# A change to a kernel

A Trainium2 kernel in raw Bass. Each change is traced through the code before it is run; then its result is given, and at the end why.

## The inputs

From the reference program:

~~~python
kernel_name = 'mk_flamingo_gated_d1_seqx_r4_583c89'
~~~

The reference program's inputs, by name, type and shape:

~~~text
x: float32 [16, 128, 1024]
ctx_4096: float32 [16, 128, 1024]
g_xattn: float32 [1]
g_ffn: float32 [1]
L0_xattn_Wq: float32 [512, 128]
L0_xattn_Wk: float32 [512, 128]
L0_xattn_Wv: float32 [512, 128]
L0_xattn_Wo: float32 [128, 512]
L0_xattn_bo: float32 [128]
L0_xattn_g: float32 [1, 128, 1]
L0_ffn_A: float32 [64, 16, 1024]
L0_ffn_B: float32 [64, 1024, 16]
L0_ffn_Wr: float32 [64, 1024]
~~~

## The kernel

This version passes the check below. Parts that the changes do not touch are left out, as marked.

~~~python
import concourse.bass as bass
from concourse import mybir
from contextlib import ExitStack
import math
def flamingo_layer(nc, x, ctx, g_xattn, g_ffn, Wq, Wk, Wv, Wo, bo, g, A, B, Wr, x2_dram, out):
    f32 = mybir.dt.float32
    f32r = mybir.dt.float32r
    i32 = mybir.dt.int32
    ALU = mybir.AluOpType
    ACT = mybir.ActivationFunctionType
    AX = mybir.AxisListType
    NB, C, N = x.shape
    HD = Wq.shape[0]
    DH = 64
    P = 128
    H = HD // DH
    CH = HD // P
    BK = N // P
    HF = N // 512
    E, R = A.shape[0], A.shape[1]
    KR = E * R
    LN_EPS = 1e-5
    MIN_SS = 1e-24
    MAGIC = 1597463007
    NEWTON = 3
    NCH = 2 + 3 * NEWTON
    NEG = -3.0e38
    def started(b):
        return not (isinstance(b, int) and b == 0)
    def wait_apart(eng, turns, *waits):
        for sem, value in waits:
# ... lines 32 to 47 left out
    def three_pass(psum, whi, wlo, mhi, mlo, start, stop):
        nc.tensor.matmul(psum, whi, mhi, start=start, stop=False)
        nc.tensor.matmul(psum, wlo, mhi, start=False, stop=False)
        return nc.tensor.matmul(psum, whi, mlo, start=False, stop=stop)
    outer = ExitStack()
    with outer:
        def const(name, shape, dt=f32):
            return outer.enter_context(nc.sbuf_tensor(name, shape, dt))
        def osem(name):
            return outer.enter_context(nc.semaphore(name))
        ident = const("ident", [P, P])
        ident_r = const("ident_r", [P, P], f32r)
        gates = const("gates", [P, 2])
        ps = outer.enter_context(nc.psum_tensor("ps", [P, 8, 512], f32))
        psK = ps[:, 0:2, :]
        psQ = ps[:, 2:4, :]
        psT = ps[:, 4:6, :]
        psX = ps[:, 6:8, :]
        with ExitStack() as ph:
            def sb(name, shape, dt=f32):
                return ph.enter_context(nc.sbuf_tensor(name, shape, dt))
            def sem(name):
                return ph.enter_context(nc.semaphore(name))
# ... lines 71 to 102 left out
            bn = sb("bn", [P, HF, 6])
# ... lines 104 to 117 left out
                sem("stats_step"), sem("var_step"), sem("nbias_done"), sem("xn_done"))
# ... lines 119 to 140 left out
            def _(sp):
                def load(dst, src, b, s):
                    sp.dma_start(dst, src[bass.ds(b, 1)].rearrange("o p n -> (o p) n")).then_inc(s, 16)
                load(ctx_in[:, :], ctx, 0, ctx_loaded)
                load(x_in[:, :], x, 0, x_loaded)
                load(x_res[:, :], x, 0, xres_loaded)
                sp.wait_ge(xn_done, 1)
                load(x_in[:, :], x, 1, x_loaded)
                def body(b, head, tail, late, ahead):
                    if late:
                        wait_apart(sp, sp_turns, (x2_done, b - 1))
                        sp.dma_start(x2_dram[bass.ds(b - 2, 1)].rearrange("o p n -> (o p) n"),
                                     x2[:, :]).then_inc(x2_stored, 16)
                        if tail:
                            load(x_res[:, :], x, b - 1, xres_loaded)
                    if ahead:
                        wait_apart(sp, sp_turns, (c_T, 2 * b + 2))
                        wait_apart(sp, sp_turns, (ctx_lo, b + 1))
                        load(ctx_in[:, :], ctx, b + 1, ctx_loaded)
# ... lines 160 to 191 left out
                def normalise(b, p):
                    pool.wait_ge(q_rec, 4 * b + p + 1)
                    v = qe[:, p % 2, :].rearrange("p (h d) -> p h d", d=DH)
                    w = qrec[:, p % 2, :].unsqueeze(2).broadcast_to([P, 2 * H, DH])
                    nc.gpsimd.tensor_tensor(v, v, w, ALU.mult).then_inc(q_norm, 1)
# ... lines 197 to 352 left out
            def _(dve):
# ... lines 354 to 356 left out
                NS = HF + 2
                def stats(b):
                    dve.wait_ge(x_loaded, 16 * (b + 1))
                    for h in range(HF):
                        nc.vector.bn_stats(bn[:, h, :], x_in[:, 512 * h:512 * h + 512]).then_inc(stats_step, 1)
                    wait_apart(dve, dve_turns, (stats_step, NS * b + HF), *([(nbias_done, b)] if started(b) else []))
                    nc.vector.bn_aggr(mv[:, :], bn[:, :, :].rearrange("p a b -> p (a b)")).then_inc(stats_step, 1)
                    dve.wait_ge(stats_step, NS * b + HF + 1)
                    nc.vector.tensor_scalar(var[:, :], mv[:, 1:2], LN_EPS, None, ALU.add).then_inc(stats_step, 1)
# ... lines 366 to 442 left out
                def gated(b, h):
                    dve.wait_ge(rn_mm, 2 * b + h + 1)
                    v = slice(512 * h, 512 * h + 512)
                    nc.vector.scalar_tensor_tensor(usb[:, v], osb[:, v], gcol[:, 0:1], psT[:, h, :],
                                                   ALU.mult, ALU.mult).then_inc(u_done, 1)
# ... lines 448 to 728 left out
        ffn_phase(nc, outer, ident, ident_r, gates, ps, started, wait_apart, rsqrt_step, three_pass, A, B, Wr, x2_dram, out)
def ffn_phase(nc, outer, ident, ident_r, gates, ps, started, wait_apart, rsqrt_step, three_pass, A, B, Wr, x2_dram, out):
    f32 = mybir.dt.float32
    f32r = mybir.dt.float32r
    ALU = mybir.AluOpType
    ACT = mybir.ActivationFunctionType
    AX = mybir.AxisListType
    NB, T, D = out.shape
    E, R = A.shape[0], A.shape[1]
    KR = E * R
    P = 128
    DC = D // P
    KC = KR // P
    EC = E // KC
    SCALING = 32.0 / R
    LN_EPS = 1e-5
    NEWTON, NCH = 3, 11
    NEG = -3.0e38
    ND = P // 16
    with ExitStack() as ph:
        def sb(name, shape, dt=f32):
            return ph.enter_context(nc.sbuf_tensor(name, shape, dt))
        def sem(name):
            return ph.enter_context(nc.semaphore(name))
        NSTG = 4
        stage = sb("stage", [P, NSTG, D])
        b_stage = sb("b_stage", [P, 2, D])
        wr_stage = sb("wr_stage", [E, D])
        aT = [sb("aT_hi", [P, DC, KR], f32r), sb("aT_lo", [P, DC, KR], f32r)]
        bT = [sb("bT_hi", [P, KC, D], f32r), sb("bT_lo", [P, KC, D], f32r)]
        wrT = [sb("wrT_hi", [P, DC, E], f32r), sb("wrT_lo", [P, DC, E], f32r)]
        gf = sb("gf", [P, 1])
        x2b = sb("x2b", [P, 2, D])
        y = sb("y", [P, D])
        yT = [sb("yT_hi", [P, DC, T], f32r), sb("yT_lo", [P, DC, T], f32r)]
        hg = sb("hg", [P, KR])
        hT = [sb("hT_hi", [P, KC, T], f32r), sb("hT_lo", [P, KC, T], f32r)]
        res = sb("res", [P, 2, D])
        bn = sb("bn2", [P, 2, 6])
        mv = sb("mv2", [P, 2])
        s1, y1, t1 = sb("s1", [P, 1]), sb("y1", [P, 1]), sb("t1", [P, 1])
        nb1 = sb("nb1", [P, 1])
# ... lines 771 to 780 left out
        st_loaded = [sem(f"st_loaded{n}") for n in range(NSTG)]
        wr_loaded = sem("wr_loaded")
        w_T, w_hi, w_lo, gf_done = sem("w2_T"), sem("w2_hi"), sem("w2_lo"), sem("gf_done")
        b_ready = sem("b_ready")
        x2_loaded = [sem("x2_loaded0"), sem("x2_loaded1")]
        out_stored = [sem("out_stored0"), sem("out_stored1")]
        stats_step, newton_step, nb_done, y_done = (
            sem("stats2_step"), sem("newton2_step"), sem("nb2_done"), sem("y_done"))
        y_T, y_hi, y_lo = sem("y_T"), sem("y_hi"), sem("y_lo")
        sc_mm, top_step, sc_exp = sem("sc_mm"), sem("top_step"), sem("sc_exp")
        h_mm, hg_done, h_T, h_hi, h_lo = (
            sem("h_mm"), sem("hg_done"), sem("h_T"), sem("h_hi"), sem("h_lo"))
        f_mm, res_done = sem("f_mm"), sem("res_done")
        psH, psF, psT, psS = ps[:, 0:2, :], ps[:, 2:4, :], ps[:, 4:6, :], ps[:, 6, 0:E]
        TB = 8
        TOP = 11
        a_rows = A.rearrange("(k e) r d -> k (e r) d", e=EC)
        b_rows = B.rearrange("(k e) (p d) r -> k p e (d r)", e=EC, d=ND)
        tasks = [("a", k) for k in range(KC)] + [("b", k) for k in range(KC)]
        block = ph.enter_context(nc.Block())
        @block.sync
        def _(sp):
            sp.dma_start(wr_stage[:, :], Wr).then_inc(wr_loaded, 16)
            for t, (kind, k) in enumerate(tasks):
                if t >= NSTG and tasks[t - NSTG][0] == "a":
                    sp.wait_ge(w_T, 2 * (t - NSTG) + 2)
                elif t >= NSTG:
                    sp.wait_ge(b_ready, tasks[t - NSTG][1] + 1)
                if kind == "a":
                    sp.dma_start(stage[:, t % NSTG, :], a_rows[k]).then_inc(st_loaded[t % NSTG], 16)
                else:
                    sp.dma_start(stage[:, t % NSTG, :].rearrange("p (e w) -> p e w", e=EC),
                                 b_rows[k]).then_inc(st_loaded[t % NSTG], 16)
            def load(b, half, value):
                sp.dma_start(x2b[:, half, :],
                             x2_dram[bass.ds(b, 1)].rearrange("o p n -> (o p) n")).then_inc(x2_loaded[half], 16)
            load(0, 0, 0)
            load(1, 1, 0)
            def pair(i, last):
                for half in range(2):
                    b = 2 * i + half
                    sp.wait_ge(res_done, 2 * b + 2)
                    sp.dma_start(out[bass.ds(b, 1)].rearrange("o p n -> (o p) n"),
                                 res[:, half, :]).then_inc(out_stored[half], 16)
                    if not last:
                        load(b + 2, half, 0)
            with sp.Fori(0, NB // 2 - 1) as i:
                pair(i, False)
            pair(NB // 2 - 1, True)
            for half in range(2):
                sp.wait_ge(out_stored[half], 16 * (NB // 2))
        def weight_part(part, kind, k, h, u):
            bank = ps[:, u % TB, :]
            if kind == "a":
                return (aT[part][:, 4 * h:4 * h + 4, k * P:k * P + P], bank.rearrange("p (n r) -> p n r", r=P))
            dst = bT[part][:, k, :].rearrange("p (q d) -> p q d", d=ND)[:, :, 4 * h:4 * h + 4]
            return dst, bank.rearrange("p (n q) -> p q n", q=P)
        @block.tensor
        def _(pe):
            for t, (kind, k) in enumerate(tasks):
                if kind == "a":
                    pe.wait_ge(st_loaded[t % NSTG], 16 * (t // NSTG + 1))
                else:
                    pe.wait_ge(b_ready, k + 1)
                for h in range(2):
                    u = 2 * t + h
                    if u >= TB:
                        pe.wait_ge(w_lo, u - TB + 1)
                    for n in range(4):
                        m = 4 * h + n
                        if kind == "a":
# ... lines 852 to 854 left out
                        last = nc.tensor.transpose(ps[:, u % TB, n * P:n * P + P], src, ident[:, :])
                    last.then_inc(w_T, 1)
            pe.wait_ge(wr_loaded, 16)
            u = 2 * len(tasks)
            pe.wait_ge(w_lo, u - TB + 1)
            for m in range(DC):
                last = nc.tensor.transpose(ps[:, u % TB, m * E:m * E + E], wr_stage[:, m * P:m * P + P],
                                           ident[0:E, 0:E])
            last.then_inc(w_T, 1)
            pe.wait_ge(w_lo, u + 1)
            def tr_y(b, before):
                pe.wait_ge(y_done, b + 1)
                for h in range(2):
                    if before is not None:
                        pe.wait_ge(h_lo, 2 * before + h + 1)
                    for n in range(4):
                        w = (4 * h + n) * P
                        last = nc.tensor.transpose(psT[:, h, n * P:n * P + P], y[:, w:w + P], ident[:, :])
                    last.then_inc(y_T, 1)
            def scores(b):
                pe.wait_ge(y_lo, 2 * b + 2)
                if started(b):
                    pe.wait_ge(top_step, TOP * (b - 1) + 1)
                for m in range(DC):
                    last = three_pass(psS, yT[0][:, m, :], yT[1][:, m, :], wrT[0][:, m, :], wrT[1][:, m, :],
                                      m == 0, m == DC - 1)
                last.then_inc(sc_mm, 1)
            def up(b, g):
                if started(b):
                    pe.wait_ge(hg_done, 2 * b - 2 + g + 1)
                v = slice(512 * g, 512 * g + 512)
                for m in range(DC):
                    last = three_pass(psH[:, g, :], yT[0][:, m, :], yT[1][:, m, :], aT[0][:, m, v], aT[1][:, m, v],
                                      m == 0, m == DC - 1)
                last.then_inc(h_mm, 1)
            def tr_h(b, g, nxt):
                pe.wait_ge(hg_done, 2 * b + g + 1)
                if nxt:
                    pe.wait_ge(y_lo, 2 * b + 2 + g + 1)
                elif not nxt:
                    pe.wait_ge(h_lo, 2 * b - 2 + g + 1)
                for n in range(4):
                    w = (4 * g + n) * P
                    last = nc.tensor.transpose(psT[:, g, n * P:n * P + P], hg[:, w:w + P], ident[:, :])
                last.then_inc(h_T, 1)
            def down(b, g):
                if started(b):
                    pe.wait_ge(res_done, 2 * b - 2 + g + 1)
                v = slice(512 * g, 512 * g + 512)
                for m in range(KC):
                    if g == 0 and m in (0, KC // 2):
                        pe.wait_ge(h_lo, 2 * b + 1 + m // (KC // 2))
                    last = three_pass(psF[:, g, :], hT[0][:, m, :], hT[1][:, m, :], bT[0][:, m, v], bT[1][:, m, v],
                                      m == 0, m == KC - 1)
                last.then_inc(f_mm, 1)
            tr_y(0, None)
            scores(0)
            def body(b, nxt):
                up(b, 0)
                up(b, 1)
                if nxt:
                    tr_y(b + 1, None if isinstance(b, int) and b == 0 else b - 1)
                tr_h(b, 0, nxt)
                tr_h(b, 1, nxt)
                if nxt:
                    scores(b + 1)
                down(b, 0)
                down(b, 1)
# ... lines 923 to 927 left out
        def _(act):
            nc.scalar.activation(gf[:, :], gates[:, 1:2], ACT.Copy, scale=SCALING).then_inc(gf_done, 1)
            for t, (kind, k) in enumerate(tasks):
                for h in range(2):
                    u = 2 * t + h
                    act.wait_ge(w_T, u + 1)
                    dst, src = weight_part(0, kind, k, h, u)
                    nc.scalar.activation(dst, src, ACT.Copy).then_inc(w_hi, 1)
            u = 2 * len(tasks)
            act.wait_ge(w_T, u + 1)
            nc.scalar.activation(wrT[0][:, :, :].rearrange("p a b -> p (a b)"), ps[:, u % TB, :],
                                 ACT.Copy).then_inc(w_hi, 1)
            def normalise(b, half):
                act.wait_ge(nb_done, b + 1)
                if started(b):
                    act.wait_ge(y_T, 2 * b)
                nc.scalar.activation(y[:, :], x2b[:, half, :], ACT.Identity, bias=nb1[:, 0:1],
                                     scale=y1[:, 0:1]).then_inc(y_done, 1)
            def hi_y(b):
                for h in range(2):
                    act.wait_ge(y_T, 2 * b + h + 1)
                    nc.scalar.activation(yT[0][:, 4 * h:4 * h + 4, :],
                                         psT[:, h, :].rearrange("p (n c) -> p n c", c=P),
                                         ACT.Copy).then_inc(y_hi, 1)
            def exp_scores(b):
                act.wait_ge(top_step, TOP * b + 3)
                nc.scalar.activation(ex[:, :], sc[:, :], ACT.Exp, bias=neg_top[:, 0:1]).then_inc(sc_exp, 1)
            def body(b, half, nxt):
                if nxt:
                    normalise(b + 1, 1 - half)
                    hi_y(b + 1)
                for g in range(2):
                    act.wait_ge(h_T, 2 * b + g + 1)
                    nc.scalar.activation(hT[0][:, 4 * g:4 * g + 4, :],
                                         psT[:, g, :].rearrange("p (n c) -> p n c", c=P),
                                         ACT.Copy).then_inc(h_hi, 1)
                if nxt:
                    exp_scores(b + 1)
            normalise(0, 0)
            hi_y(0)
            exp_scores(0)
            body(0, 0, True)
            with act.Fori(0, NB // 2 - 1) as i:
                body(2 * i + 1, 1, True)
                body(2 * i + 2, 0, True)
            body(NB - 1, 1, False)
        @block.vector
        def _(dve):
            def reorder(k):
                t = KC + k
                dve.wait_ge(st_loaded[t % NSTG], 16 * (t // NSTG + 1))
                if k >= 2:
                    dve.wait_ge(w_T, 2 * (t - 2) + 2)
                nc.vector.tensor_copy(b_stage[:, k % 2, :].rearrange("p (d e r) -> p e d r", e=EC, d=ND),
                                      stage[:, t % NSTG, :].rearrange("p (e d r) -> p e d r", e=EC, d=ND)
                                      ).then_inc(b_ready, 1)
            for t, (kind, k) in enumerate(tasks):
                if t + 1 >= KC and t + 1 < 2 * KC:
                    reorder(t + 1 - KC)
                for h in range(2):
                    u = 2 * t + h
                    dve.wait_ge(w_hi, u + 1)
                    dst, src = weight_part(1, kind, k, h, u)
                    hi, _ = weight_part(0, kind, k, h, u)
                    nc.vector.tensor_tensor(dst, src, hi.bitcast(f32), ALU.subtract).then_inc(w_lo, 1)
            u = 2 * len(tasks)
            dve.wait_ge(w_hi, u + 1)
            nc.vector.tensor_tensor(wrT[1][:, :, :].rearrange("p a b -> p (a b)"), ps[:, u % TB, :],
                                    wrT[0][:, :, :].rearrange("p a b -> p (a b)").bitcast(f32),
                                    ALU.subtract).then_inc(w_lo, 1)
            dve.wait_ge(gf_done, 1)
            NS = 4
            def stats(b, half, value):
                dve.wait_ge(x2_loaded[half], value)
                for h in range(2):
                    nc.vector.bn_stats(bn[:, h, :], x2b[:, half, 512 * h:512 * h + 512]).then_inc(stats_step, 1)
                wait_apart(dve, dve_turns, (stats_step, NS * b + 2), *([(y_done, b)] if started(b) else []))
                nc.vector.bn_aggr(mv[:, :], bn[:, :, :].rearrange("p a b -> p (a b)")).then_inc(stats_step, 1)
                dve.wait_ge(stats_step, NS * b + 3)
                nc.vector.tensor_scalar(s1[:, :], mv[:, 1:2], LN_EPS, None, ALU.add).then_inc(stats_step, 1)
                dve.wait_ge(stats_step, NS * b + 4)
                for k in range(NCH):
                    rsqrt_step(dve, k, y1[:, :], t1[:, :], s1[:, :], newton_step, NCH * b)
                dve.wait_ge(newton_step, NCH * (b + 1))
                nc.vector.scalar_tensor_tensor(nb1[:, :], mv[:, 0:1], -1.0, y1[:, :], ALU.mult,
                                               ALU.mult).then_inc(nb_done, 1)
            def lo_y(b):
                for h in range(2):
                    dve.wait_ge(y_hi, 2 * b + h + 1)
                    nc.vector.tensor_tensor(yT[1][:, 4 * h:4 * h + 4, :],
                                            psT[:, h, :].rearrange("p (n c) -> p n c", c=P),
                                            yT[0][:, 4 * h:4 * h + 4, :].bitcast(f32),
                                            ALU.subtract).then_inc(y_lo, 1)
            def route(b):
                step = [0]
                def link(ins, alone=False):
                    step[0] += 1
                    ins.then_inc(top_step, 1)
# ... lines 1026 to 1043 left out
            def gated(b, g):
                dve.wait_ge(h_mm, 2 * b + g + 1)
                if started(b):
                    dve.wait_ge(h_T, 2 * b)
                n = 512 // R
                nc.vector.tensor_tensor(hg[:, 512 * g:512 * g + 512].rearrange("p (e r) -> p e r", r=R),
                                        psH[:, g, :].rearrange("p (e r) -> p e r", r=R),
                                        gate[:, n * g:n * g + n].unsqueeze(2).broadcast_to([P, n, R]),
                                        ALU.mult).then_inc(hg_done, 1)
            def lo_h(b):
                for g in range(2):
                    dve.wait_ge(h_hi, 2 * b + g + 1)
                    nc.vector.tensor_tensor(hT[1][:, 4 * g:4 * g + 4, :],
                                            psT[:, g, :].rearrange("p (n c) -> p n c", c=P),
                                            hT[0][:, 4 * g:4 * g + 4, :].bitcast(f32),
                                            ALU.subtract).then_inc(h_lo, 1)
            def result(b, half, pairs):
                for g in range(2):
                    dve.wait_ge(f_mm, 2 * b + g + 1)
                    if g == 0 and started(pairs):
                        dve.wait_ge(out_stored[half], 16 * pairs)
                    v = slice(512 * g, 512 * g + 512)
                    nc.vector.scalar_tensor_tensor(res[:, half, v], psF[:, g, :], gf[:, 0:1], x2b[:, half, v],
                                                   ALU.mult, ALU.add).then_inc(res_done, 1)
            def body(b, half, pairs, nxt):
                if nxt:
                    loads = pairs + 1 + half
                    stats(b + 1, 1 - half, 16 * loads)
                gated(b, 0)
                gated(b, 1)
                if nxt:
                    lo_y(b + 1)
                lo_h(b)
                if nxt:
                    route(b + 1)
                result(b, half, pairs)
            stats(0, 0, 16)
            lo_y(0)
            route(0)
            body(0, 0, 0, True)
            body(1, 1, 0, True)
            with dve.Fori(1, NB // 2 - 1) as i:
                body(2 * i, 0, i, True)
                body(2 * i + 1, 1, i, True)
            body(NB - 2, 0, NB // 2 - 1, True)
            body(NB - 1, 1, NB // 2 - 1, False)
_INS = ["x", "ctx_4096", "g_xattn", "g_ffn", "L0_xattn_Wq", "L0_xattn_Wk", "L0_xattn_Wv", "L0_xattn_Wo",
        "L0_xattn_bo", "L0_xattn_g", "L0_ffn_A", "L0_ffn_B", "L0_ffn_Wr"]
def kernel(**inputs):
# ... lines 1093 to 1098 left out
    for name in _INS:
        a = _np.ascontiguousarray(inputs[name])
        arrays[f"in_{name}"] = a
        args.append(nc.dram_tensor(f"in_{name}", a.shape, _mybir.dt.from_np(a.dtype), kind="ExternalInput").ap())
    shape = tuple(inputs["x"].shape)
    scratch = nc.dram_tensor("x2_scratch", shape, _mybir.dt.float32, kind="Internal").ap()
    out = nc.dram_tensor("out_0", shape, _mybir.dt.float32, kind="ExternalOutput").ap()
# ... lines 1106 to 1109 left out
~~~

## The check

Each version is built for the chip and then run in the instruction-level simulator with its race detector on. The run must end, and the outputs must be finite and agree with the reference within bounds. A version can fail by a data race, a semaphore race, a deadlock, NaN or inf, wrong values, a read of memory that it has not written, or a refusal by the build. The simulator fills memory that was never written with NaN and refuses most reads of bytes that still belong to an earlier tile.

## Change 1, to the kernel above

~~~diff
--- before.py
+++ after.py
@@ -58,6 +58,8 @@
         ident = const("ident", [P, P])
         ident_r = const("ident_r", [P, P], f32r)
         gates = const("gates", [P, 2])
+        stage = const("stage", [P, 4, A.shape[2]])
+        st_loaded = [osem(f"st_loaded{n}") for n in range(4)]
         ps = outer.enter_context(nc.psum_tensor("ps", [P, 8, 512], f32))
         psK = ps[:, 0:2, :]
         psQ = ps[:, 2:4, :]
@@ -144,6 +146,8 @@
                 load(ctx_in[:, :], ctx, 0, ctx_loaded)
                 load(x_in[:, :], x, 0, x_loaded)
                 load(x_res[:, :], x, 0, xres_loaded)
+                for t in range(4):
+                    load_weight_rows(sp, t, A, B, stage, st_loaded, None, None)
                 sp.wait_ge(xn_done, 1)
                 load(x_in[:, :], x, 1, x_loaded)
                 def body(b, head, tail, late, ahead):
@@ -726,8 +730,29 @@
                         tr_k(b, 3, ("q", b, 1))
                         shift_q(b, 3)
                 run(pe, body)
-        ffn_phase(nc, outer, ident, ident_r, gates, ps, started, wait_apart, rsqrt_step, three_pass, A, B, Wr, x2_dram, out)
-def ffn_phase(nc, outer, ident, ident_r, gates, ps, started, wait_apart, rsqrt_step, three_pass, A, B, Wr, x2_dram, out):
+        ffn_phase(nc, ident, gates, ps, stage, st_loaded, started, wait_apart, rsqrt_step, three_pass, A, B, Wr,
+                  x2_dram, out)
+def load_weight_rows(sp, t, A, B, stage, st_loaded, b_ready, w_T):
+    E, R, D = A.shape
+    P = 128
+    EC, KC, ND = P // R, E * R // P, D // P
+    slots = len(st_loaded)
+    if t >= slots:
+        before = t - slots
+        if before < KC:
+            sp.wait_ge(w_T, 2 * before + 2)
+        else:
+            k = before - KC
+            sp.wait_ge(b_ready[k % 2], k // 2 + 1)
+    slot = stage[:, t % slots, :]
+    if t < KC:
+        sp.dma_start(slot, A.rearrange("(k e) r d -> k (e r) d", e=EC)[t]).then_inc(st_loaded[t % slots], 16)
+    else:
+        sp.dma_start(slot.rearrange("p (e w) -> p e w", e=EC),
+                     B.rearrange("(k e) (p d) r -> k p e (d r)", e=EC, d=ND)[t - KC]
+                     ).then_inc(st_loaded[t % slots], 16)
+def ffn_phase(nc, ident, gates, ps, stage, st_loaded, started, wait_apart, rsqrt_step, three_pass, A, B, Wr,
+              x2_dram, out):
     f32 = mybir.dt.float32
     f32r = mybir.dt.float32r
     ALU = mybir.AluOpType
@@ -744,26 +769,28 @@
     LN_EPS = 1e-5
     NEWTON, NCH = 3, 11
     NEG = -3.0e38
-    ND = P // 16
+    ND = D // P
+    SLOTS = 4
     with ExitStack() as ph:
         def sb(name, shape, dt=f32):
             return ph.enter_context(nc.sbuf_tensor(name, shape, dt))
         def sem(name):
             return ph.enter_context(nc.semaphore(name))
-        NSTG = 4
-        stage = sb("stage", [P, NSTG, D])
+        NSTG = len(st_loaded)
         b_stage = sb("b_stage", [P, 2, D])
         wr_stage = sb("wr_stage", [E, D])
         aT = [sb("aT_hi", [P, DC, KR], f32r), sb("aT_lo", [P, DC, KR], f32r)]
         bT = [sb("bT_hi", [P, KC, D], f32r), sb("bT_lo", [P, KC, D], f32r)]
-        wrT = [sb("wrT_hi", [P, DC, E], f32r), sb("wrT_lo", [P, DC, E], f32r)]
+        wrT = sb("wrT", [P, DC, E])
         gf = sb("gf", [P, 1])
-        x2b = sb("x2b", [P, 2, D])
+        x2_own = sb("x2_own", [P, 2, D])
+        x2b = [x2_own[:, 0, :], x2_own[:, 1, :], stage[:, 0, :], stage[:, 1, :]]
+        res = b_stage
         y = sb("y", [P, D])
+        yf = sb("yf", [P, DC, T])
         yT = [sb("yT_hi", [P, DC, T], f32r), sb("yT_lo", [P, DC, T], f32r)]
         hg = sb("hg", [P, KR])
         hT = [sb("hT_hi", [P, KC, T], f32r), sb("hT_lo", [P, KC, T], f32r)]
-        res = sb("res", [P, 2, D])
         bn = sb("bn2", [P, 2, 6])
         mv = sb("mv2", [P, 2])
         s1, y1, t1 = sb("s1", [P, 1]), sb("y1", [P, 1]), sb("t1", [P, 1])
@@ -778,148 +805,175 @@
         grec = sb("grec", [P, 1])
         gate = sb("gate", [P, E])
         dve_turns = sem("dve2_turns")
-        st_loaded = [sem(f"st_loaded{n}") for n in range(NSTG)]
-        wr_loaded = sem("wr_loaded")
+        wr_loaded, wr_T, wr_done = sem("wr_loaded"), sem("wr_T"), sem("wr_done")
         w_T, w_hi, w_lo, gf_done = sem("w2_T"), sem("w2_hi"), sem("w2_lo"), sem("gf_done")
-        b_ready = sem("b_ready")
-        x2_loaded = [sem("x2_loaded0"), sem("x2_loaded1")]
+        b_ready = [sem("b_ready0"), sem("b_ready1")]
+        x2_loaded = [sem(f"x2_loaded{n}") for n in range(SLOTS)]
         out_stored = [sem("out_stored0"), sem("out_stored1")]
         stats_step, newton_step, nb_done, y_done = (
             sem("stats2_step"), sem("newton2_step"), sem("nb2_done"), sem("y_done"))
-        y_T, y_hi, y_lo = sem("y_T"), sem("y_hi"), sem("y_lo")
+        y_T, y_full, y_hi, y_lo = sem("y_T"), sem("y_full"), sem("y_hi"), sem("y_lo")
         sc_mm, top_step, sc_exp = sem("sc_mm"), sem("top_step"), sem("sc_exp")
         h_mm, hg_done, h_T, h_hi, h_lo = (
             sem("h_mm"), sem("hg_done"), sem("h_T"), sem("h_hi"), sem("h_lo"))
         f_mm, res_done = sem("f_mm"), sem("res_done")
-        psH, psF, psT, psS = ps[:, 0:2, :], ps[:, 2:4, :], ps[:, 4:6, :], ps[:, 6, 0:E]
-        TB = 8
+        psH, psF, psY, psG, psS = ps[:, 0:2, :], ps[:, 2:4, :], ps[:, 4:6, :], ps[:, 6, :], ps[:, 7, 0:E]
         TOP = 11
-        a_rows = A.rearrange("(k e) r d -> k (e r) d", e=EC)
-        b_rows = B.rearrange("(k e) (p d) r -> k p e (d r)", e=EC, d=ND)
-        tasks = [("a", k) for k in range(KC)] + [("b", k) for k in range(KC)]
+        def bank_of(u):
+            return u % 4 if u < 2 * KC else (2, 3, 6)[(u - 2 * KC) % 3]
+        def weight_part(part, t, h):
+            bank = ps[:, bank_of(2 * t + h), :]
+            if t < KC:
+                return (aT[part][:, 4 * h:4 * h + 4, t * P:t * P + P], bank.rearrange("p (n r) -> p n r", r=P))
+            dst = bT[part][:, t - KC, :].rearrange("p (q d) -> p q d", d=ND)[:, :, 4 * h:4 * h + 4]
+            return dst, bank.rearrange("p (n q) -> p q n", q=P)
+        def reorder(copy, k):
+            return copy(b_stage[:, k % 2, :].rearrange("p (d e r) -> p e d r", e=EC, d=ND),
+                        stage[:, (KC + k) % NSTG, :].rearrange("p (e d r) -> p e d r", e=EC, d=ND)
+                        ).then_inc(b_ready[k % 2], 1)
         block = ph.enter_context(nc.Block())
         @block.sync
         def _(sp):
+            def load(b, slot):
+                sp.dma_start(x2b[slot],
+                             x2_dram[bass.ds(b, 1)].rearrange("o p n -> (o p) n")).then_inc(x2_loaded[slot], 16)
+            load(0, 0)
             sp.dma_start(wr_stage[:, :], Wr).then_inc(wr_loaded, 16)
-            for t, (kind, k) in enumerate(tasks):
-                if t >= NSTG and tasks[t - NSTG][0] == "a":
-                    sp.wait_ge(w_T, 2 * (t - NSTG) + 2)
-                elif t >= NSTG:
-                    sp.wait_ge(b_ready, tasks[t - NSTG][1] + 1)
-                if kind == "a":
-                    sp.dma_start(stage[:, t % NSTG, :], a_rows[k]).then_inc(st_loaded[t % NSTG], 16)
-                else:
-                    sp.dma_start(stage[:, t % NSTG, :].rearrange("p (e w) -> p e w", e=EC),
-                                 b_rows[k]).then_inc(st_loaded[t % NSTG], 16)
-            def load(b, half, value):
-                sp.dma_start(x2b[:, half, :],
-                             x2_dram[bass.ds(b, 1)].rearrange("o p n -> (o p) n")).then_inc(x2_loaded[half], 16)
-            load(0, 0, 0)
-            load(1, 1, 0)
-            def pair(i, last):
-                for half in range(2):
-                    b = 2 * i + half
+            for t in range(NSTG, 2 * KC):
+                load_weight_rows(sp, t, A, B, stage, st_loaded, b_ready, w_T)
+                if t == NSTG + 1:
+                    load(1, 1)
+            for slot in (2, 3):
+                k = KC - NSTG + slot - 2
+                sp.wait_ge(b_ready[k % 2], k // 2 + 1)
+                load(slot, slot)
+            def group(i, last):
+                for j in range(SLOTS):
+                    b = SLOTS * i + j
                     sp.wait_ge(res_done, 2 * b + 2)
                     sp.dma_start(out[bass.ds(b, 1)].rearrange("o p n -> (o p) n"),
-                                 res[:, half, :]).then_inc(out_stored[half], 16)
+                                 res[:, j % 2, :]).then_inc(out_stored[j % 2], 16)
                     if not last:
-                        load(b + 2, half, 0)
-            with sp.Fori(0, NB // 2 - 1) as i:
-                pair(i, False)
-            pair(NB // 2 - 1, True)
+                        load(b + SLOTS, j)
+            with sp.Fori(0, NB // SLOTS - 1) as i:
+                group(i, False)
+            group(NB // SLOTS - 1, True)
             for half in range(2):
                 sp.wait_ge(out_stored[half], 16 * (NB // 2))
-        def weight_part(part, kind, k, h, u):
-            bank = ps[:, u % TB, :]
-            if kind == "a":
-                return (aT[part][:, 4 * h:4 * h + 4, k * P:k * P + P], bank.rearrange("p (n r) -> p n r", r=P))
-            dst = bT[part][:, k, :].rearrange("p (q d) -> p q d", d=ND)[:, :, 4 * h:4 * h + 4]
-            return dst, bank.rearrange("p (n q) -> p q n", q=P)
+        @block.gpsimd
+        def _(pool):
+            def lo_y(b):
+                for h in range(2):
+                    n = slice(4 * h, 4 * h + 4)
+                    pool.wait_ge(y_hi, 2 * b + h + 1)
+                    nc.gpsimd.tensor_tensor(yT[1][:, n, :], yf[:, n, :], yT[0][:, n, :].bitcast(f32),
+                                            ALU.subtract).then_inc(y_lo, 1)
+            for k in range(1, KC, 2):
+                t = KC + k
+                pool.wait_ge(st_loaded[t % NSTG], 16 * (t // NSTG + 1))
+                if k >= 2:
+                    pool.wait_ge(w_T, 2 * (t - 2) + 2)
+                reorder(nc.gpsimd.tensor_copy, k)
+                if k == 1:
+                    lo_y(0)
+            with pool.Fori(1, NB) as b:
+                lo_y(b)
         @block.tensor
         def _(pe):
-            for t, (kind, k) in enumerate(tasks):
-                if kind == "a":
+            def weight(t):
+                if t < KC:
                     pe.wait_ge(st_loaded[t % NSTG], 16 * (t // NSTG + 1))
                 else:
-                    pe.wait_ge(b_ready, k + 1)
+                    k = t - KC
+                    pe.wait_ge(b_ready[k % 2], k // 2 + 1)
                 for h in range(2):
                     u = 2 * t + h
-                    if u >= TB:
-                        pe.wait_ge(w_lo, u - TB + 1)
+                    ahead = 4 if t < KC else min(3, u - 2 * KC + 1)
+                    if u >= ahead:
+                        pe.wait_ge(w_lo, u - ahead + 1)
                     for n in range(4):
                         m = 4 * h + n
-                        if kind == "a":
+                        if t < KC:
                             src = stage[:, t % NSTG, m * P:m * P + P]
                         else:
                             src = b_stage[:, k % 2, m * P:m * P + P]
-                        last = nc.tensor.transpose(ps[:, u % TB, n * P:n * P + P], src, ident[:, :])
+                        last = nc.tensor.transpose(ps[:, bank_of(u), n * P:n * P + P], src, ident[:, :])
                     last.then_inc(w_T, 1)
-            pe.wait_ge(wr_loaded, 16)
-            u = 2 * len(tasks)
-            pe.wait_ge(w_lo, u - TB + 1)
-            for m in range(DC):
-                last = nc.tensor.transpose(ps[:, u % TB, m * E:m * E + E], wr_stage[:, m * P:m * P + P],
-                                           ident[0:E, 0:E])
-            last.then_inc(w_T, 1)
-            pe.wait_ge(w_lo, u + 1)
-            def tr_y(b, before):
+            def tr_y(b):
                 pe.wait_ge(y_done, b + 1)
                 for h in range(2):
-                    if before is not None:
-                        pe.wait_ge(h_lo, 2 * before + h + 1)
+                    if started(b):
+                        pe.wait_ge(y_full, 2 * b - 2 + h + 1)
                     for n in range(4):
                         w = (4 * h + n) * P
-                        last = nc.tensor.transpose(psT[:, h, n * P:n * P + P], y[:, w:w + P], ident[:, :])
+                        last = nc.tensor.transpose(psY[:, h, n * P:n * P + P], y[:, w:w + P], ident[:, :])
                     last.then_inc(y_T, 1)
             def scores(b):
-                pe.wait_ge(y_lo, 2 * b + 2)
+                pe.wait_ge(y_full, 2 * b + 2)
                 if started(b):
                     pe.wait_ge(top_step, TOP * (b - 1) + 1)
                 for m in range(DC):
-                    last = three_pass(psS, yT[0][:, m, :], yT[1][:, m, :], wrT[0][:, m, :], wrT[1][:, m, :],
-                                      m == 0, m == DC - 1)
+                    last = nc.tensor.matmul(psS, yf[:, m, :], wrT[:, m, :], start=m == 0, stop=m == DC - 1)
                 last.then_inc(sc_mm, 1)
-            def up(b, g):
+            def up(b, g, chunks):
+                if g == 0 and chunks[0] == 0:
+                    pe.wait_ge(y_lo, 2 * b + 2)
                 if started(b):
                     pe.wait_ge(hg_done, 2 * b - 2 + g + 1)
                 v = slice(512 * g, 512 * g + 512)
-                for m in range(DC):
+                for m in chunks:
                     last = three_pass(psH[:, g, :], yT[0][:, m, :], yT[1][:, m, :], aT[0][:, m, v], aT[1][:, m, v],
                                       m == 0, m == DC - 1)
-                last.then_inc(h_mm, 1)
-            def tr_h(b, g, nxt):
+                if chunks[-1] == DC - 1:
+                    last.then_inc(h_mm, 1)
+            def tr_h(b, g):
                 pe.wait_ge(hg_done, 2 * b + g + 1)
-                if nxt:
-                    pe.wait_ge(y_lo, 2 * b + 2 + g + 1)
-                elif not nxt:
-                    pe.wait_ge(h_lo, 2 * b - 2 + g + 1)
+                if g == 1 or started(b):
+                    pe.wait_ge(h_lo, 2 * b + g)
+                else:
+                    pe.wait_ge(w_lo, 4 * KC)
                 for n in range(4):
                     w = (4 * g + n) * P
-                    last = nc.tensor.transpose(psT[:, g, n * P:n * P + P], hg[:, w:w + P], ident[:, :])
+                    last = nc.tensor.transpose(psG[:, n * P:n * P + P], hg[:, w:w + P], ident[:, :])
                 last.then_inc(h_T, 1)
-            def down(b, g):
+            def down(b):
+                for part in range(2):
+                    pe.wait_ge(h_lo, 2 * b + part + 1)
+                    for g in range(2):
+                        if part == 0 and started(b):
+                            pe.wait_ge(res_done, 2 * b - 2 + g + 1)
+                        v = slice(512 * g, 512 * g + 512)
+                        for m in range(KC // 2 * part, KC // 2 * (part + 1)):
+                            last = three_pass(psF[:, g, :], hT[0][:, m, :], hT[1][:, m, :], bT[0][:, m, v],
+                                              bT[1][:, m, v], m == 0, m == KC - 1)
+                        if part == 1:
+                            last.then_inc(f_mm, 1)
+            def body(b, nxt):
                 if started(b):
-                    pe.wait_ge(res_done, 2 * b - 2 + g + 1)
-                v = slice(512 * g, 512 * g + 512)
-                for m in range(KC):
-                    if g == 0 and m in (0, KC // 2):
-                        pe.wait_ge(h_lo, 2 * b + 1 + m // (KC // 2))
-                    last = three_pass(psF[:, g, :], hT[0][:, m, :], hT[1][:, m, :], bT[0][:, m, v], bT[1][:, m, v],
-                                      m == 0, m == KC - 1)
-                last.then_inc(f_mm, 1)
-            tr_y(0, None)
-            scores(0)
-            def body(b, nxt):
-                up(b, 0)
-                up(b, 1)
+                    up(b, 0, range(DC))
                 if nxt:
-                    tr_y(b + 1, None if isinstance(b, int) and b == 0 else b - 1)
-                tr_h(b, 0, nxt)
-                tr_h(b, 1, nxt)
+                    tr_y(b + 1)
+                tr_h(b, 0)
+                if started(b):
+                    up(b, 1, range(DC))
                 if nxt:
                     scores(b + 1)
-                down(b, 0)
-                down(b, 1)
+                tr_h(b, 1)
+                down(b)
+            for t in range(KC):
+                weight(t)
+                if t == 1:
+                    pe.wait_ge(wr_loaded, 16)
+                    for m in range(DC):
+                        last = nc.tensor.transpose(ps[:, 7, m * E:m * E + E], wr_stage[:, m * P:m * P + P],
+                                                   ident[0:E, 0:E])
+                    last.then_inc(wr_T, 1)
+            tr_y(0)
+            pe.wait_ge(wr_done, 1)
+            scores(0)
+            for k in range(KC):
+                weight(KC + k)
+                up(0, 2 * k // KC, range(2 * k % KC, 2 * k % KC + 2))
             body(0, True)
             with pe.Fori(1, NB - 1) as b:
                 body(b, True)
@@ -927,80 +981,92 @@
         @block.scalar
         def _(act):
             nc.scalar.activation(gf[:, :], gates[:, 1:2], ACT.Copy, scale=SCALING).then_inc(gf_done, 1)
-            for t, (kind, k) in enumerate(tasks):
+            def hi_weight(t):
                 for h in range(2):
-                    u = 2 * t + h
-                    act.wait_ge(w_T, u + 1)
-                    dst, src = weight_part(0, kind, k, h, u)
+                    act.wait_ge(w_T, 2 * t + h + 1)
+                    dst, src = weight_part(0, t, h)
                     nc.scalar.activation(dst, src, ACT.Copy).then_inc(w_hi, 1)
-            u = 2 * len(tasks)
-            act.wait_ge(w_T, u + 1)
-            nc.scalar.activation(wrT[0][:, :, :].rearrange("p a b -> p (a b)"), ps[:, u % TB, :],
-                                 ACT.Copy).then_inc(w_hi, 1)
-            def normalise(b, half):
+            def normalise(b, slot):
                 act.wait_ge(nb_done, b + 1)
                 if started(b):
                     act.wait_ge(y_T, 2 * b)
-                nc.scalar.activation(y[:, :], x2b[:, half, :], ACT.Identity, bias=nb1[:, 0:1],
+                nc.scalar.activation(y[:, :], x2b[slot], ACT.Identity, bias=nb1[:, 0:1],
                                      scale=y1[:, 0:1]).then_inc(y_done, 1)
-            def hi_y(b):
+            def full_y(b):
+                if started(b):
+                    act.wait_ge(sc_mm, b)
+                    act.wait_ge(y_lo, 2 * b)
                 for h in range(2):
                     act.wait_ge(y_T, 2 * b + h + 1)
-                    nc.scalar.activation(yT[0][:, 4 * h:4 * h + 4, :],
-                                         psT[:, h, :].rearrange("p (n c) -> p n c", c=P),
-                                         ACT.Copy).then_inc(y_hi, 1)
+                    nc.scalar.activation(yf[:, 4 * h:4 * h + 4, :],
+                                         psY[:, h, :].rearrange("p (n c) -> p n c", c=P),
+                                         ACT.Copy).then_inc(y_full, 1)
+            def hi_y(b):
+                act.wait_ge(y_full, 2 * b + 2)
+                if started(b):
+                    act.wait_ge(h_mm, 2 * b)
+                for h in range(2):
+                    n = slice(4 * h, 4 * h + 4)
+                    nc.scalar.activation(yT[0][:, n, :], yf[:, n, :], ACT.Copy).then_inc(y_hi, 1)
+            def hi_h(b, g):
+                act.wait_ge(h_T, 2 * b + g + 1)
+                nc.scalar.activation(hT[0][:, 4 * g:4 * g + 4, :], psG.rearrange("p (n c) -> p n c", c=P),
+                                     ACT.Copy).then_inc(h_hi, 1)
             def exp_scores(b):
                 act.wait_ge(top_step, TOP * b + 3)
                 nc.scalar.activation(ex[:, :], sc[:, :], ACT.Exp, bias=neg_top[:, 0:1]).then_inc(sc_exp, 1)
-            def body(b, half, nxt):
+            def body(b, slot, nxt, nxt2):
                 if nxt:
-                    normalise(b + 1, 1 - half)
+                    full_y(b + 1)
+                hi_h(b, 0)
+                hi_h(b, 1)
+                if nxt:
                     hi_y(b + 1)
-                for g in range(2):
-                    act.wait_ge(h_T, 2 * b + g + 1)
-                    nc.scalar.activation(hT[0][:, 4 * g:4 * g + 4, :],
-                                         psT[:, g, :].rearrange("p (n c) -> p n c", c=P),
-                                         ACT.Copy).then_inc(h_hi, 1)
-                if nxt:
                     exp_scores(b + 1)
-            normalise(0, 0)
+                if nxt2:
+                    normalise(b + 2, (slot + 2) % SLOTS)
+            for t in range(KC):
+                hi_weight(t)
+                if t == 2:
+                    act.wait_ge(wr_T, 1)
+                    nc.scalar.activation(wrT[:, :, :].rearrange("p a b -> p (a b)"), ps[:, 7, :],
+                                         ACT.Copy).then_inc(wr_done, 1)
+                if t == 5:
+                    normalise(0, 0)
+            full_y(0)
             hi_y(0)
+            hi_weight(KC)
             exp_scores(0)
-            body(0, 0, True)
-            with act.Fori(0, NB // 2 - 1) as i:
-                body(2 * i + 1, 1, True)
-                body(2 * i + 2, 0, True)
-            body(NB - 1, 1, False)
+            for k in range(1, KC):
+                hi_weight(KC + k)
+                if k == 4:
+                    normalise(1, 1)
+            for b in range(SLOTS):
+                body(b, b, True, True)
+            with act.Fori(1, NB // SLOTS - 1) as i:
+                for j in range(SLOTS):
+                    body(SLOTS * i + j, j, True, True)
+            for j in range(SLOTS):
+                body(NB - SLOTS + j, j, j < SLOTS - 1, j < SLOTS - 2)
         @block.vector
         def _(dve):
-            def reorder(k):
+            def lo_weight(t):
+                for h in range(2):
+                    dve.wait_ge(w_hi, 2 * t + h + 1)
+                    dst, src = weight_part(1, t, h)
+                    hi, _ = weight_part(0, t, h)
+                    nc.vector.tensor_tensor(dst, src, hi.bitcast(f32), ALU.subtract).then_inc(w_lo, 1)
+            def reorder_even(k):
                 t = KC + k
                 dve.wait_ge(st_loaded[t % NSTG], 16 * (t // NSTG + 1))
                 if k >= 2:
                     dve.wait_ge(w_T, 2 * (t - 2) + 2)
-                nc.vector.tensor_copy(b_stage[:, k % 2, :].rearrange("p (d e r) -> p e d r", e=EC, d=ND),
-                                      stage[:, t % NSTG, :].rearrange("p (e d r) -> p e d r", e=EC, d=ND)
-                                      ).then_inc(b_ready, 1)
-            for t, (kind, k) in enumerate(tasks):
-                if t + 1 >= KC and t + 1 < 2 * KC:
-                    reorder(t + 1 - KC)
+                reorder(nc.vector.tensor_copy, k)
+            NS = 4
+            def stats(b, slot, uses):
+                dve.wait_ge(x2_loaded[slot], 16 * (uses + 1))
                 for h in range(2):
-                    u = 2 * t + h
-                    dve.wait_ge(w_hi, u + 1)
-                    dst, src = weight_part(1, kind, k, h, u)
-                    hi, _ = weight_part(0, kind, k, h, u)
-                    nc.vector.tensor_tensor(dst, src, hi.bitcast(f32), ALU.subtract).then_inc(w_lo, 1)
-            u = 2 * len(tasks)
-            dve.wait_ge(w_hi, u + 1)
-            nc.vector.tensor_tensor(wrT[1][:, :, :].rearrange("p a b -> p (a b)"), ps[:, u % TB, :],
-                                    wrT[0][:, :, :].rearrange("p a b -> p (a b)").bitcast(f32),
-                                    ALU.subtract).then_inc(w_lo, 1)
-            dve.wait_ge(gf_done, 1)
-            NS = 4
-            def stats(b, half, value):
-                dve.wait_ge(x2_loaded[half], value)
-                for h in range(2):
-                    nc.vector.bn_stats(bn[:, h, :], x2b[:, half, 512 * h:512 * h + 512]).then_inc(stats_step, 1)
+                    nc.vector.bn_stats(bn[:, h, :], x2b[slot][:, 512 * h:512 * h + 512]).then_inc(stats_step, 1)
                 wait_apart(dve, dve_turns, (stats_step, NS * b + 2), *([(y_done, b)] if started(b) else []))
                 nc.vector.bn_aggr(mv[:, :], bn[:, :, :].rearrange("p a b -> p (a b)")).then_inc(stats_step, 1)
                 dve.wait_ge(stats_step, NS * b + 3)
@@ -1011,13 +1077,6 @@
                 dve.wait_ge(newton_step, NCH * (b + 1))
                 nc.vector.scalar_tensor_tensor(nb1[:, :], mv[:, 0:1], -1.0, y1[:, :], ALU.mult,
                                                ALU.mult).then_inc(nb_done, 1)
-            def lo_y(b):
-                for h in range(2):
-                    dve.wait_ge(y_hi, 2 * b + h + 1)
-                    nc.vector.tensor_tensor(yT[1][:, 4 * h:4 * h + 4, :],
-                                            psT[:, h, :].rearrange("p (n c) -> p n c", c=P),
-                                            yT[0][:, 4 * h:4 * h + 4, :].bitcast(f32),
-                                            ALU.subtract).then_inc(y_lo, 1)
             def route(b):
                 step = [0]
                 def link(ins, alone=False):
@@ -1044,49 +1103,57 @@
             def gated(b, g):
                 dve.wait_ge(h_mm, 2 * b + g + 1)
                 if started(b):
-                    dve.wait_ge(h_T, 2 * b)
+                    dve.wait_ge(h_T, 2 * b - 1 + g)
                 n = 512 // R
                 nc.vector.tensor_tensor(hg[:, 512 * g:512 * g + 512].rearrange("p (e r) -> p e r", r=R),
                                         psH[:, g, :].rearrange("p (e r) -> p e r", r=R),
                                         gate[:, n * g:n * g + n].unsqueeze(2).broadcast_to([P, n, R]),
                                         ALU.mult).then_inc(hg_done, 1)
-            def lo_h(b):
-                for g in range(2):
-                    dve.wait_ge(h_hi, 2 * b + g + 1)
-                    nc.vector.tensor_tensor(hT[1][:, 4 * g:4 * g + 4, :],
-                                            psT[:, g, :].rearrange("p (n c) -> p n c", c=P),
-                                            hT[0][:, 4 * g:4 * g + 4, :].bitcast(f32),
-                                            ALU.subtract).then_inc(h_lo, 1)
-            def result(b, half, pairs):
+            def lo_h(b, g):
+                dve.wait_ge(h_hi, 2 * b + g + 1)
+                nc.vector.tensor_tensor(hT[1][:, 4 * g:4 * g + 4, :], psG.rearrange("p (n c) -> p n c", c=P),
+                                        hT[0][:, 4 * g:4 * g + 4, :].bitcast(f32),
+                                        ALU.subtract).then_inc(h_lo, 1)
+            def result(b, slot, stores):
                 for g in range(2):
                     dve.wait_ge(f_mm, 2 * b + g + 1)
-                    if g == 0 and started(pairs):
-                        dve.wait_ge(out_stored[half], 16 * pairs)
+                    if g == 0 and started(stores):
+                        dve.wait_ge(out_stored[slot % 2], 16 * stores)
                     v = slice(512 * g, 512 * g + 512)
-                    nc.vector.scalar_tensor_tensor(res[:, half, v], psF[:, g, :], gf[:, 0:1], x2b[:, half, v],
+                    nc.vector.scalar_tensor_tensor(res[:, slot % 2, v], psF[:, g, :], gf[:, 0:1], x2b[slot][:, v],
                                                    ALU.mult, ALU.add).then_inc(res_done, 1)
-            def body(b, half, pairs, nxt):
-                if nxt:
-                    loads = pairs + 1 + half
-                    stats(b + 1, 1 - half, 16 * loads)
+            def body(i, slot, nxt, nxt2):
+                b = SLOTS * i + slot
                 gated(b, 0)
+                lo_h(b, 0)
+                if nxt2:
+                    stats(b + 2, (slot + 2) % SLOTS, i + (slot + 2) // SLOTS)
                 gated(b, 1)
-                if nxt:
-                    lo_y(b + 1)
-                lo_h(b)
+                lo_h(b, 1)
                 if nxt:
                     route(b + 1)
-                result(b, half, pairs)
-            stats(0, 0, 16)
-            lo_y(0)
+                result(b, slot, 2 * i + slot // 2)
+            dve.wait_ge(gf_done, 1)
+            for t in range(KC):
+                lo_weight(t)
+                if t == 3:
+                    stats(0, 0, 0)
+                if t == KC - 2:
+                    reorder_even(0)
             route(0)
-            body(0, 0, 0, True)
-            body(1, 1, 0, True)
-            with dve.Fori(1, NB // 2 - 1) as i:
-                body(2 * i, 0, i, True)
-                body(2 * i + 1, 1, i, True)
-            body(NB - 2, 0, NB // 2 - 1, True)
-            body(NB - 1, 1, NB // 2 - 1, False)
+            for k in range(KC):
+                if k % 2 == 1 and k + 1 < KC:
+                    reorder_even(k + 1)
+                lo_weight(KC + k)
+                if k == 1:
+                    stats(1, 1, 0)
+            for j in range(SLOTS):
+                body(0, j, True, True)
+            with dve.Fori(1, NB // SLOTS - 1) as i:
+                for j in range(SLOTS):
+                    body(i, j, True, True)
+            for j in range(SLOTS):
+                body(NB // SLOTS - 1, j, j < SLOTS - 1, j < SLOTS - 2)
 _INS = ["x", "ctx_4096", "g_xattn", "g_ffn", "L0_xattn_Wq", "L0_xattn_Wk", "L0_xattn_Wv", "L0_xattn_Wo",
         "L0_xattn_bo", "L0_xattn_g", "L0_ffn_A", "L0_ffn_B", "L0_ffn_Wr"]
 def kernel(**inputs):
~~~

### Trace

1. Hunks in order.
 - Constants: `stage` [P,4,1024] and `st_loaded[0..3]` become outer.
 - Phase 1 SP: loads t=0..3 into `stage`.
 - `load_weight_rows` replaces the SP task loop.
 - Allocations: `wrT` is a single f32, `yf` is new, `res = b_stage`, `x2b` has four slots (two own, then stage 0 and 1).
 - Semaphores: `b_ready` is a pair, `x2_loaded` is four; `wr_T`, `wr_done` and `y_full` are new.
 - PSUM: psH 0-1, psF 2-3, psY 4-5, psG 6, psS 7; weights use banks 0-3, then 2, 3, 6.
 - SP: groups of four.
 - Pool: odd reorders and `lo_y`.
 - PE: interleaved `up(0)`, split `down`.
 - ACT and DVE: `normalise` and `stats` run two ahead.

2. Shapes. `up` covers two 512 halves, so KR=1024 and KC=8. `wrT` fills a 512-column bank over DC=8, so E=64, R=16 and EC=8. ND was 128//16=8 and is now 1024//128=8, which agrees. In the helper EC=P//R=8, the same. The A and B views are the old ones.

3. Space in phase 2, bytes per partition: idents and gates 1032, stage 16384, b_stage 8192, wr_stage 4096, aT 65536, bT 65536, wrT 2048, x2_own 8192, y 4096, yf 4096, yT 8192, hg 4096, hT 8192. Sum 199688, plus small tiles. The SBUF page of the Trainium skill gives about 208 KiB (212992), so it fits. Phase 1 grows by 16384 and its allocations are mostly left out, so that total cannot be formed.

4. Do the phase 1 preloads lose their ordering? t=0..3 wait on nothing, and `stage` has no other phase 1 user. PE waits `st_loaded[t % NSTG]` >= 16 before reading. t=4 reloads slot 0 after `w_T` >= 2, raised after those transposes. One DMA per semaphore is in flight. Closed.

5. Stage reuse. t=8..11 wait w_T 10, 12, 14, 16. t=12 waits `b_ready[0]` >= 1 (k=0), t=13 `b_ready[1]` >= 1, and t=14, 15 wait for 2. For x2 slot 2, k=8-4+0=4 gives `b_ready[0]` >= 3, which is reorders 0, 2, 4; stage 0 last held t=12, k=4. Slot 3 takes k=5 and stage 1. DVE alone raises `b_ready[0]` and Pool alone `b_ready[1]`, so the counts are unambiguous.

6. b_stage. Reorder k waits w_T 2(t-2)+2: k=2 needs 18, which is weight(8) transposed; k=3 needs 20; k=7 needs 28. As `res`, its first write follows `f_mm` >= 1. PE completes matmuls in order, so the earlier transposes have read it by then, and they followed both reorder engines. Closed.

7. Weight banks. For u<16, bank u%4 is reused after `w_lo` u-3. At u=16, ahead=1 and w_lo>=16. u=17 and u=18 also need 16. At u=19, bank 2 again needs 17, so u=16 has been split. `up(0)` uses banks 0-1 only after weight(8), hence after w_lo 16, when all of aT exists. Bank 6 passes to `tr_h(0,0)` behind `w_lo` 32, which also frees 2-3 for `down` and completes bT. Bank 7: wr transposes, `wr_T`, ACT copy, `wr_done`, then `scores(0)`.

8. Does the prologue cycle? PE weights 0-1 and the wr transposes need no later work. ACT waits `wr_T` after t=2. DVE runs `stats(0)` after lo_weight(3), and ACT's `normalise(0)` comes after hi_weight(5). DVE's reorder 0 waits for load t=8, which needs w_T 10, already reached. PE then does tr_y(0); ACT full_y(0) gives y_full 2 and scores(0) runs. DVE route(0) needs the exp, which ACT issues after hi_weight(8). PE weight(8) needs w_lo 16, done before route(0), so there is no cycle. `up(0)` needs y_lo 2: Pool does reorder 1 (load t=9 needs w_T 12), then lo_y(0), fed by hi_y(0), which ACT issues before hi_weight(8). Reorder 6 needs w_T 26, from weight(12), whose u=25 needs w_lo 23, supplied by lo_weight(11). `stats(1)` waits y_done 1; `normalise(1)` waits y_T 2. All reachable.

9. Body b=0. PE: tr_y(1) (y_done 2, y_full 1 and 2), tr_h(0,0), scores(1), tr_h(0,1) (h_lo 1), down. ACT: full_y(1) needs sc_mm 1, y_lo 2, y_T 3 and 4. DVE: gated(0,0), lo_h(0,0), stats(2) needing y_done 2 and x2_loaded[2], then gated(0,1), lo_h(0,1), route(1), result(0). ACT's hi_y(1) needs h_mm 2, present, and normalise(2) follows. At b=1 tr_y(2) needs y_done 3, from normalise(2), which needs only route(1) and stats(2), both before result(0). No cycle.

10. Steady overwrites at b.
 - yf: `full_y(b)` waits sc_mm b and y_lo 2b, covering PE and Pool.
 - yT: `hi_y(b)` waits h_mm 2b; Pool's write follows y_hi. ACT's reread of yf waits y_full 2b+2.
 - psY: tr_y(b) waits y_full 2b-2+h+1, and nobody else reads it now.
 - psG: tr_h waits h_lo 2b and 2b+1, and DVE reads after h_hi, so ACT and DVE do not collide.
 - hg: waits h_T 2b-1 and 2b, the correct half each time.
 - hT: hi_h(b) follows h_T, which follows down(b-1) on PE.
 - psF: res_done 2b-1 and 2b for the two halves, waited at part 0.

11. x2b and stores. stats(4) runs in b=2 with uses 0+1, so it waits 32 on slot 0; SP loads 4 after res_done 2, past every reader. result(2) waits out_stored[0] >= 16 (stores=1); result(4) waits 32 (2i=2). In the last group j<3 and j<2 match on ACT and DVE, and Pool's loop ends at NB. NB must be a multiple of four.

12. Is x2_dram read too early? The load moves to the head of phase 2. Rows 0-3 were stored early in phase 1, but the final store and its wait are in omitted lines. Does `gate` settle before gated(b,0), with stats no longer between? The old last body also ran route, result, gated with no stats between. Route's tail is omitted, so this rests on that unseen code being adequate in both places.

13. Operands. Pool touches only SBUF: stage, b_stage, yf, yT. Its copy has three free dims. `lo_y` subtracts in fp32. Scores use two f32 operands with one start and one stop, at least as exact as the split product. `x2b[slot][:, v]` slices an AP, which is allowed.

14. Weighing. No fault is found in the printed lines. The riskiest new access is the x2 load into stage 0 and 1, closed by `sp.wait_ge(b_ready[k % 2], k // 2 + 1)` with k=4 and 5. Residual doubt is phase 1 space and the omitted route tail. The forecast is that it passes.

Verdict before the run: it passes the check (chance of passing: 84 in 100).

### Result

The version passed the check.

## Why change 1 passed

A near version deadlocked:

~~~text
DeadlockException: Deadlock detected!
simulate(): machine quiescent with 30 timeline(s) still parked — deadlock:
  core 0 I-2609: parked on SemWait { wait: SyncWait { sync_type: semaphore, id: 174, ant_name: Some("b_ready1"), wait_mode: sem_ge_imm, wait_value: Some(2), wait_reg: None }, receive_overhead_ns: 0 }
  core 0 I-2713: parked on SemWait { wait: SyncWait { sync_type: semaphore, id: 169, ant_name: Some("w2_T"), wait_mode: sem_ge_imm, wait_value: Some(20), wait_reg: None }, receive_overhead_ns: 35 }
[cut]
~~~

From that version to this one:

~~~diff
--- before.py
+++ after.py
@@ -863,4 +863,10 @@
         @block.gpsimd
         def _(pool):
+            def lo_y(b):
+                for h in range(2):
+                    n = slice(4 * h, 4 * h + 4)
+                    pool.wait_ge(y_hi, 2 * b + h + 1)
+                    nc.gpsimd.tensor_tensor(yT[1][:, n, :], yf[:, n, :], yT[0][:, n, :].bitcast(f32),
+                                            ALU.subtract).then_inc(y_lo, 1)
             for k in range(1, KC, 2):
                 t = KC + k
@@ -869,11 +875,6 @@
                     pool.wait_ge(w_T, 2 * (t - 2) + 2)
                 reorder(nc.gpsimd.tensor_copy, k)
-            def lo_y(b):
-                for h in range(2):
-                    n = slice(4 * h, 4 * h + 4)
-                    pool.wait_ge(y_hi, 2 * b + h + 1)
-                    nc.gpsimd.tensor_tensor(yT[1][:, n, :], yf[:, n, :], yT[0][:, n, :].bitcast(f32),
-                                            ALU.subtract).then_inc(y_lo, 1)
-            lo_y(0)
+                if k == 1:
+                    lo_y(0)
             with pool.Fori(1, NB) as b:
                 lo_y(b)
~~~

The fragile place is the Pool queue in the weight prologue. PE issues `weight(KC + k)` and then a chunk of `up(0, ...)`. After `weight(8)`, the first chunk runs `pe.wait_ge(y_lo, 2 * b + 2)`, i.e. `y_lo` >= 2, and `w_T` stands at 18. Only Pool's `lo_y(0)` raises `y_lo`. Pool's next reorder, k=3 (t=11), waits `2 * (t - 2) + 2` = 20, which needs `weight(9)`. Hence `lo_y(0)` must precede reorder 3, and `if k == 1: lo_y(0)` places it there. Reorder 1 waits on no PE step beyond the load.

The near version ran all four odd reorders first. Pool then waited for `w_T` 20, and PE, in `up(0, ...)`, waited for `y_lo` 2 from behind it. The message shows `w2_T` >= 20 (I-2713). By the printed lines this is Pool: ACT would stop at 19, SP asks at most 16, and DVE's even reorders ask 18, 22 or 26. It also shows `b_ready1` >= 2 (I-2609), which is likely SP's load of t=15 waiting on reorder 3. PE's parked wait falls in the cut part, so it is inferred. The rule comes from the code: each engine's stream passes its waits in program order, so an increment must not stand behind a wait that needs it.

On a chip. No chip run of this version is shown, and a pass in the simulator leaves that open.

The trace in hindsight. The forecast was right. Step 8 decided it: it placed `lo_y(0)` after reorder 1 and fed `up(0)` from it, though it never said that reorder 3's wait for 20 would block a later placement. Step 9 is false in "which needs only route(1) and stats(2)": `normalise(2)` also waits `y_T` >= 4 and sits behind `hi_h(0, 1)` and `hi_y(1)`. These are reachable, so no cycle follows. The sum 199688 and the counts 16, 17, 23, 26 and 32 recount correctly.

Step 12 rests on left-out lines for the final `x2_dram` store and the tail of `route`; phase 1 space was also unprinted. The pass settles these for the check only.

To carry over. When work that feeds one engine moves to another engine's queue that also prepares weights, check that its increment stands before any wait in that queue that needs the consumer to go further.
